# A change to a kernel

A Trainium2 kernel in Tile. Each change is traced through the code before it is run; then its result is given, and at the end why.

## The inputs

From the reference program:

~~~python
kernel_name = 'mk_conv_seq_d2_conv_nhwc256_111516'
def setup_inputs(seed: int = 0):
    np.random.seed(seed)
    _w = jnp.asarray
    def _rec_inputs():
        import jax
        import jax.numpy as jnp
        _gk = jax.random.key(seed)
        x = -0.0005207 + 1.001 * jax.random.normal(jax.random.fold_in(_gk, 1), (8, 32, 32, 256), jnp.float32)
        return x
    x = _rec_inputs()
    def _L0_conv_setup():
        import jax, jax.numpy as jnp
        import numpy as np
        N_CHANNELS = 256
        N_HEADS = 4
        key = jax.random.key(seed)
        k_x, k_qkv, k_out, k_b = jax.random.split(key, 4)
        C, h = (N_CHANNELS, N_HEADS)
        x = jax.random.normal(k_x, (8, 32, 32, C), dtype=jnp.float32)
        W_qkv = jax.random.normal(k_qkv, (C, h * C * 3), dtype=jnp.float32) * C ** (-0.5)
        W_out = jax.random.normal(k_out, (h * C, C), dtype=jnp.float32) * (h * C) ** (-0.5)
        b_out = jnp.zeros((C,), dtype=jnp.float32)
        return {'x': x, 'W_qkv': W_qkv, 'W_out': W_out, 'b_out': b_out}
    _L0_conv_all = _L0_conv_setup()
    _L0_conv_in = {k: v for k, v in _L0_conv_all.items() if k in ('W_qkv', 'W_out', 'b_out', )}
    del _L0_conv_all
    def _L1_conv_setup():
        import jax, jax.numpy as jnp
        import numpy as np
        key = jax.random.key(seed)
        ks = jax.random.split(key, 8)
        B, H, W, C = (4, 64, 64, 256)
        Ck = C // 8
        x = jax.random.normal(ks[0], (B, H, W, C), dtype=jnp.float32)
        Wf = jax.random.normal(ks[1], (C, Ck), dtype=jnp.float32) * (1.0 / np.sqrt(C))
        Wg = jax.random.normal(ks[2], (C, Ck), dtype=jnp.float32) * (1.0 / np.sqrt(C))
        Wh = jax.random.normal(ks[3], (C, C), dtype=jnp.float32) * (1.0 / np.sqrt(C))
        bf = jnp.zeros((Ck,), dtype=jnp.float32)
        bg = jnp.zeros((Ck,), dtype=jnp.float32)
        bh = jnp.zeros((C,), dtype=jnp.float32)
        gamma = jax.random.normal(ks[4], (), dtype=jnp.float32) * 0.1
        return {'x': x, 'Wf': Wf, 'bf': bf, 'Wg': Wg, 'bg': bg, 'Wh': Wh, 'bh': bh, 'gamma': gamma}
    _L1_conv_all = _L1_conv_setup()
    _L1_conv_in = {k: v for k, v in _L1_conv_all.items() if k in ('Wf', 'bf', 'Wg', 'bg', 'Wh', 'bh', 'gamma', )}
    del _L1_conv_all
    return {
        "x": x,
        "L0_conv_W_qkv": _L0_conv_in["W_qkv"],
        "L0_conv_W_out": _L0_conv_in["W_out"],
        "L0_conv_b_out": _L0_conv_in["b_out"],
        "L1_conv_Wf": _L1_conv_in["Wf"],
        "L1_conv_bf": _L1_conv_in["bf"],
        "L1_conv_Wg": _L1_conv_in["Wg"],
        "L1_conv_bg": _L1_conv_in["bg"],
        "L1_conv_Wh": _L1_conv_in["Wh"],
        "L1_conv_bh": _L1_conv_in["bh"],
        "L1_conv_gamma": _L1_conv_in["gamma"],
    }
~~~

## The kernel

This version passes the check below.

~~~python
from contextlib import ExitStack
from functools import partial
import concourse.bass as bass
import concourse.tile as tile
from concourse import mybir
from concourse.bass import ts
from concourse import bass_isa
from concourse.masks import make_identity
from concourse._compat import with_exitstack
F32 = mybir.dt.float32
AF = mybir.ActivationFunctionType
ALU = mybir.AluOpType
AX = mybir.AxisListType
PSUM = bass.MemoryType.PSUM
P = 128
@with_exitstack
def kernel_body(
    ctx: ExitStack,
    tc: tile.TileContext,
    x: bass.AP,
    w_qkv: bass.AP,
    w_out: bass.AP,
    b_out: bass.AP,
    w_f: bass.AP,
    b_f: bass.AP,
    w_g: bass.AP,
    b_g: bass.AP,
    w_h: bass.AP,
    b_h: bass.AP,
    gamma: bass.AP,
    out: bass.AP,
):
    nc = tc.nc
    B, H, W, C = x.shape
    N = H * W
    HEADS = w_qkv.shape[1] // (3 * C)
    CK = w_f.shape[1]
    CC = C // P
    NT = N // P
    NB = 512
    NBLK = N // NB
    HT = NB // P
    CV = C + 4
    SCALE = C ** (-0.5)
    x_v = x.rearrange("b h w c -> b (h w) c").rearrange("b (k p t) c -> b p k (t c)", p=P, t=HT)
    out_v = out.rearrange("b h w c -> b (h w) c").rearrange("b (k p t) c -> b p k (t c)", p=P, t=HT)
    const = ctx.enter_context(tc.tile_pool(name="const", bufs=1))
    sb1 = ctx.enter_context(tc.tile_pool(name="sb1", bufs=1))
    sb2 = ctx.enter_context(tc.tile_pool(name="sb2", bufs=2))
    sb3 = ctx.enter_context(tc.tile_pool(name="sb3", bufs=3))
    HB = NB // 2
    HN = N // 2
    small = ctx.enter_context(tc.tile_pool(name="small", bufs=8))
    ps_s = ctx.enter_context(tc.tile_pool(name="ps_s", bufs=4, space=PSUM))
    ps_m = ctx.enter_context(tc.tile_pool(name="ps_m", bufs=2, space=PSUM))
    ps_a = ctx.enter_context(tc.tile_pool(name="ps_a", bufs=2, space=PSUM))
    ctx.enter_context(tc.manual_schedule(engines={mybir.EngineType.PE}))
    rows = {}
    def load_x(b):
        t = sb2.tile([P, NT, C], F32, tag="rows", name=f"x_{b}")
        for k in range(NBLK):
            nc.sync.dma_start(
                t[:, ts(k, HT), :].rearrange("p t c -> p (t c)"), x_v[b][:, k, :]
            )
        rows[b] = t
    load_x(0)
    ident = const.tile([P, P], F32, tag="ident", name="ident")
    make_identity(nc, ident)
    wqkv_v = w_qkv.rearrange("(cc p) d -> p cc d", p=P)
    wout_v = w_out.rearrange("(k p) c -> p k c", p=P)
    wh_sb = const.tile([P, CC, C], F32, tag="wh", name="wh_sb")
    wfg_sb = const.tile([P, CC, P], F32, tag="wfg", name="wfg_sb")
    bout_sb = const.tile([P, C], F32, tag="bout", name="bout_sb")
    bfg_sb = const.tile([P, 1], F32, tag="bfg", name="bfg_sb")
    bh_sb = const.tile([P, C], F32, tag="bh", name="bh_sb")
    gamma_sb = const.tile([P, 1], F32, tag="gamma", name="gamma_sb")
    def load_rest():
        with nc.allow_non_contiguous_dma(reason="small bias vectors, loaded once"):
            nc.sync.dma_start(bout_sb, b_out.partition_broadcast(P))
            for r in range(P // CK):
                w, bias = (w_f, b_f) if r < P // CK // 2 else (w_g, b_g)
                nc.sync.dma_start(
                    wfg_sb[:, :, ts(r, CK)], w.rearrange("(cc p) k -> p cc k", p=P)
                )
                nc.sync.dma_start(bfg_sb[ts(r, CK), :], bias.unsqueeze(1))
            nc.sync.dma_start(wh_sb, w_h.rearrange("(cc p) d -> p cc d", p=P))
            nc.sync.dma_start(bh_sb, b_h.partition_broadcast(P))
            nc.sync.dma_start(gamma_sb, gamma.partition_broadcast(P))
        nc.vector.tensor_scalar(bh_sb, bh_sb, gamma_sb, None, ALU.mult)
    def copy_on(i, dst, src):
        if i % 2 == 0:
            nc.vector.tensor_copy(dst, src)
        else:
            nc.scalar.copy(dst, src)
    folded = {}
    weights = {}
    wblocks = {}
    def load_weights(pair):
        t = sb3.tile([P, NT, NB], F32, tag="s", name=f"w_{pair}").rearrange("p j i -> p (j i)")
        nw, no = CC * 3 * C, CC * C
        for i in range(2):
            h = 2 * pair + i
            w = t[:, i * nw : (i + 1) * nw].rearrange("p (c d) -> p c d", c=CC)
            wo = t[:, 2 * nw + i * no : 2 * nw + (i + 1) * no].rearrange(
                "p (c d) -> p c d", c=CC
            )
            nc.scalar.dma_start(w, wqkv_v[:, :, ts(h, 3 * C)])
            nc.scalar.dma_start(wo, wout_v[:, ts(h, CC), :])
            weights[h] = w, wo
    def sum_a(eng, sums, a11, a12, a21, a22):
        s1, s2, s3, s4 = sums
        eng.tensor_tensor(s1, a21, a22, ALU.add)
        eng.tensor_tensor(s2, s1, a11, ALU.subtract)
        eng.tensor_tensor(s3, a11, a21, ALU.subtract)
        eng.tensor_tensor(s4, a12, s2, ALU.subtract)
    def sum_b(eng, sums, b11, b12, b21, b22):
        t2, t3, t4 = sums
        eng.tensor_tensor(t3, b22, b12, ALU.subtract)
        eng.tensor_tensor(b12, b12, b11, ALU.subtract)
        eng.tensor_tensor(t2, b22, b12, ALU.subtract)
        eng.tensor_tensor(t4, b21, t2, ALU.subtract)
    def seven(name, parts, operands, outs, after=None):
        banks, sbs = {}, {}
        def bank(k):
            banks[k] = ps_s.tile([P, NB], F32, tag="ps", name=f"ps{k}_{name}")
        def product(k, number, first=False):
            for i in range(parts):
                lhsT, rhs = operands(number, i)
                nc.tensor.matmul(
                    banks[k][:, ts(i, NB // parts)],
                    lhsT=lhsT,
                    rhs=rhs,
                    start=first and i == 0,
                    stop=True,
                    skip_group_check=True,
                )
        def scratch(k):
            sbs[k] = sb2.tile([P, NB], F32, tag=k, name=f"{k}_{name}")
            return sbs[k]
        def shaped(ap):
            return ap.rearrange("p (k i) -> p k i", k=parts)
        def add(dst, k, other):
            nc.vector.tensor_tensor(dst, shaped(banks[k]), shaped(other), ALU.add)
        def one():
            for k, number in (("x", 1), ("y", 6), ("z", 5)):
                bank(k)
                product(k, number, True)
            nc.scalar.copy(scratch("e1"), banks["x"])
            add(shaped(scratch("u2")), "y", sbs["e1"])
        def two():
            product("x", 2)
            product("y", 7)
            nc.scalar.copy(outs["11"](), shaped(banks["x"]))
            add(shaped(scratch("u3")), "y", sbs["e1"])
            add(outs["22"](), "z", sbs["u3"])
        def three():
            product("y", 4)
            product("z", 3)
            add(outs["21"](), "y", sbs["e1"])
            add(outs["12"](), "z", sbs["u2"])
            if after is not None:
                after()
        return [one, two, three]
    def fold_weights(h):
        wT = []
        folded[h] = []
        def turn(i, what):
            w, _ = weights[h]
            pt = ps_m.tile([P, NB], F32, tag="pm", name=f"pw{what}_{h}")
            for d in range(CC):
                for c in range(CC):
                    nc.tensor.transpose(
                        pt[:, d * C + c * P : d * C + (c + 1) * P],
                        w[:, c, i * C + d * P : i * C + (d + 1) * P],
                        ident,
                    )
            t = sb2.tile([P, NB], F32, tag=("e1", "u2", "u3")[i], name=f"w{what}T_{h}")
            copy_on(i, t, pt)
            wT.append(t.rearrange("p (d c) -> p d c", d=CC))
        def multiply(i, what):
            wqT, wkT, wvT = wT
            pm = ps_m.tile([P, NB], F32, tag="pm", name=f"p{what}_{h}")
            for c in range(CC):
                for d in range(CC):
                    nc.tensor.matmul(
                        pm[:, ts(c, C)],
                        lhsT=(wqT, wvT)[i][:, d, ts(c, P)],
                        rhs=wkT[:, d, :] if i == 0 else weights[h][1][:, d, :],
                        start=(d == 0),
                        stop=(d == CC - 1),
                    )
            t = const.tile([P, CC, C], F32, tag=f"{what}{h}", name=f"{what}{h}")
            copy_on(i, t.rearrange("p c e -> p (c e)"), pm)
            folded[h].append(t)
            if i == 0:
                sums = const.tile([P, 3, P], F32, tag=f"wt{h}", name=f"wt{h}")
                blocks = [t[:, c, ts(e, P)] for c in range(CC) for e in range(CC)]
                sum_b(nc.gpsimd, [sums[:, k, :] for k in range(3)], *blocks)
                b11, b12, b21, b22 = blocks
                wblocks[h] = dict(
                    zip((1, 2, 3, 4, 5, 6, 7), (b11, b21, b22, sums[:, 2, :], b12,
                                                sums[:, 0, :], sums[:, 1, :]))
                )
        tasks = [partial(turn, i, what) for i, what in enumerate(("q", "k", "v"))]
        tasks += [partial(multiply, i, what) for i, what in enumerate(("wqk", "wvo"))]
        return tasks
    xT_of, xblocks = {}, {}
    def transpose_rows(b, layer):
        def task(k, c):
            if (b, layer) not in xT_of:
                xT_of[b, layer] = sb2.tile([P, CC, N], F32, tag="xT", name=f"x{layer}T_{b}")
            pt = ps_m.tile([P, NB], F32, tag="pm", name=f"px{layer}_{b}_{k}_{c}")
            for t in range(HT):
                nc.tensor.transpose(
                    pt[:, ts(t, P)], rows[b][:, k * HT + t, ts(c, P)], ident
                )
            copy_on(c, xT_of[b, layer][:, c, ts(k, NB)], pt)
            if layer == 0 and (k, c) == (NBLK - 1, CC - 1):
                xT = xT_of[b, 0]
                sums = sb2.tile([P, 4, HN], F32, tag="xs", name=f"xs_{b}")
                a11, a12, a21, a22 = [xT[:, c, ts(k, HN)] for k in range(2) for c in range(CC)]
                s1, s2, s3, s4 = [sums[:, i, :] for i in range(4)]
                sum_a(nc.gpsimd, (s1, s2, s3, s4), a11, a12, a21, a22)
                xblocks[b] = dict(
                    zip((1, 2, 3, 4, 5, 6, 7), (a11, a12, s4, a22, s1, s2, s3))
                )
        return [partial(task, k, c) for k in range(NBLK) for c in range(CC)]
    def project_T(name, w, width, src, evacuate):
        def task(k, d):
            m = min(P, width - d * P)
            pm = ps_m.tile([P, NB], F32, tag="pm", name=f"pm_{name}_{d}_{k}")
            for c in range(CC):
                nc.tensor.matmul(
                    pm[:m],
                    lhsT=w()[:, c, d * P : d * P + m],
                    rhs=src()[:, c, ts(k, NB)],
                    start=(c == 0),
                    stop=(c == CC - 1),
                )
            evacuate(d, k, pm[:m])
        return [
            partial(task, k, d) for k in range(NBLK) for d in range((width + P - 1) // P)
        ]
    def project_rows(name, w, src, evacuate):
        def task(t2):
            pm = ps_m.tile([P, NB], F32, tag="pm", name=f"pr_{name}_{t2}")
            for j in range(2):
                for c in range(CC):
                    nc.tensor.matmul(
                        pm[:, ts(j, C)],
                        lhsT=src()[:, c, ts(2 * t2 + j, P)],
                        rhs=w()[:, c, :],
                        start=(c == 0),
                        stop=(c == CC - 1),
                    )
            evacuate(t2, pm.rearrange("p (t c) -> p t c", c=C))
        return [partial(task, t2) for t2 in range(NT // 2)]
    def values_tile(name):
        v = sb2.tile([P, NT, CV], F32, tag="v", name=name)
        nc.gpsimd.memset(v[:, :, C : C + 1], 1.0)
        return v
    class Layer0:
        scale = SCALE
        def __init__(self, b, h):
            self.b, self.h, self.name = b, h, f"{b}_{h}"
            self.s = {}
        def early(self):
            return transpose_rows(self.b, 0) if self.h == 0 else []
        def queries(self):
            b, h = self.b, self.h
            def quarter(d, k):
                if d == 0 and k == 0:
                    self.q = sb2.tile([P, CC, N], F32, tag="q", name=f"q_{self.name}")
                return self.q[:, d, ts(k, HN)].unsqueeze(1)
            def after():
                sums = sb2.tile([P, 3, NBLK, HB], F32, tag="qs", name=f"qs_{self.name}")
                q = self.q.rearrange("p c (k e i) -> p c e k i", k=NBLK, e=2)
                blocks = [q[:, c, e] for c in range(CC) for e in range(2)]
                sum_b(nc.gpsimd, [sums[:, k] for k in range(3)], *blocks)
                b11, b12, b21, b22 = blocks
                self.blocks = dict(
                    zip((1, 2, 3, 4, 5, 6, 7),
                        (b11, b21, b22, sums[:, 2], b12, sums[:, 0], sums[:, 1]))
                )
            return seven(
                f"q_{self.name}", 1,
                lambda number, i: (wblocks[h][number], xblocks[b][number]),
                {
                    "11": lambda: quarter(0, 0), "12": lambda: quarter(1, 0),
                    "21": lambda: quarter(0, 1), "22": lambda: quarter(1, 1),
                },
                after,
            )
        def scores(self, blk):
            n = f"{self.name}_{blk}"
            half = NT // 2
            soft = Softmax(self, blk)
            tasks = []
            for g in range(0, half, 2):
                def out(j, e, g=g):
                    return soft.tile()[:, j * half + g : j * half + g + 2, ts(e, HB)]
                tasks += seven(
                    f"{n}_{g}", 2,
                    lambda number, i, g=g: (
                        xblocks[self.b][number][:, ts(g + i, P)],
                        self.blocks[number][:, blk, :],
                    ),
                    {
                        "11": partial(out, 0, 0), "12": partial(out, 0, 1),
                        "21": partial(out, 1, 0), "22": partial(out, 1, 1),
                    },
                    partial(soft.have, [(g, g + 2), (half + g, half + g + 2)]),
                )
            return tasks
        def store_v(self, t2, pm):
            v = self.v[:, 2 * t2 : 2 * t2 + 2, :C]
            if self.h == 0:
                nc.vector.tensor_tensor(
                    v, pm, bout_sb.unsqueeze(1).broadcast_to([P, 2, C]), ALU.add
                )
            else:
                copy_on(t2, v, pm)
        def values(self):
            def start():
                self.v = values_tile(f"v_{self.name}")
            return [start] + project_rows(
                f"v_{self.name}", lambda: folded[self.h][1], lambda: xT_of[self.b, 0],
                self.store_v,
            )
        def done(self, blk):
            pass
    class Layer1:
        scale = 1.0
        def __init__(self, b):
            self.b, self.name = b, f"{b}_l1"
            self.s = {}
        def store_fg(self, d, k, pm):
            low, high, n = slice(0, P // 2), slice(P // 2, P), ts(k, NB)
            for dst, own, other in ((self.f, low, high), (self.g, high, low)):
                nc.scalar.activation(dst[own, n], pm[own], AF.Identity, bias=bfg_sb[own])
                nc.vector.tensor_copy(dst[other, n], dst[own, n])
        def early(self):
            return transpose_rows(self.b, 1)
        def queries(self):
            b = self.b
            def start():
                self.f = sb1.tile([P, N], F32, tag="f", name=f"f_{b}")
                self.g = sb1.tile([P, N], F32, tag="g", name=f"g_{b}")
            return [start] + project_T(
                f"fg_{b}", lambda: wfg_sb, P, lambda: xT_of[b, 1], self.store_fg
            )
        def values(self):
            def start():
                self.v = values_tile(f"v_{self.name}")
            return [start] + project_rows(
                f"v_{self.name}", lambda: wh_sb, lambda: xT_of[self.b, 1],
                lambda t2, pm: nc.vector.scalar_tensor_tensor(
                    self.v[:, 2 * t2 : 2 * t2 + 2, :C], pm, gamma_sb,
                    bh_sb.unsqueeze(1).broadcast_to([P, 2, C]), ALU.mult, ALU.add,
                ),
            )
        def scores(self, blk):
            n = f"{self.name}_{blk}"
            four = P // CK
            soft = Softmax(self, blk)
            def task(j0):
                pms = []
                for r in range(four):
                    pm = ps_s.tile([P, NB], F32, tag="ps", name=f"ps_{n}_{j0 + r}")
                    nc.tensor.matmul(
                        pm,
                        lhsT=self.f[ts(r, CK), ts(j0 + r, P)],
                        rhs=self.g[ts(r, CK), ts(blk, NB)],
                        start=True,
                        stop=True,
                    )
                    pms.append(pm)
                for r, pm in enumerate(pms):
                    nc.scalar.copy(soft.tile()[:, j0 + r, :], pm)
                soft.have([(j0, j0 + 2), (j0 + 2, j0 + four)])
            return [partial(task, j0) for j0 in range(0, NT, four)]
        def done(self, blk):
            nc.sync.dma_start(
                out_v[self.b][:, blk, :],
                rows[self.b][:, ts(blk, HT), :].rearrange("p t c -> p (t c)"),
            )
    class Softmax:
        def __init__(self, a, blk):
            self.a, self.blk, self.n = a, blk, f"{a.name}_{blk}"
            self.m = []
        def tile(self):
            if self.blk not in self.a.s:
                self.a.s[self.blk] = sb3.tile([P, NT, NB], F32, tag="s", name=f"s_{self.n}")
            return self.a.s[self.blk]
        def have(self, pairs):
            s, m, n = self.tile(), self.m, self.n
            t = sb1.tile([P, 2, NB], F32, tag=f"m{len(m)}", name=f"m{len(m)}_{n}")
            nc.vector.tensor_tensor(t, *[s[:, lo:hi, :] for lo, hi in pairs], ALU.max)
            m.append(t)
            if len(m) < 2:
                return
            nc.vector.tensor_tensor(m[0], m[0], m[1], ALU.max)
            smax = sb2.tile([P, NB], F32, tag="smax", name=f"smax_{n}")
            nc.vector.tensor_tensor(smax, m[0][:, 0, :], m[0][:, 1, :], ALU.max)
            cmax = sb2.tile([P, NB], F32, tag="cmax", name=f"cmax_{n}")
            nc.gpsimd.partition_all_reduce(cmax, smax, P, bass_isa.ReduceOp.max)
            for k in range(4):
                part = s[:, ts(k, NT // 4), :]
                nc.vector.tensor_tensor(
                    part, part, cmax.unsqueeze(1).broadcast_to([P, NT // 4, NB]),
                    ALU.subtract,
                )
                nc.scalar.activation(part, part, AF.Exp, scale=self.a.scale)
    def values(a, blk):
        def task(ti):
            p, v = a.s[blk], a.v
            pm = ps_a.tile([P, NB], F32, tag="pa", name=f"pa_{a.name}_{blk}_{ti}")
            for j in range(NT):
                nc.tensor.matmul(
                    pm[:, : C + 1],
                    lhsT=p[:, j, ts(ti, P)],
                    rhs=v[:, j, : C + 1],
                    start=(j == 0),
                    stop=(j == NT - 1),
                )
            r = small.tile([P, 1], F32, tag="r", name=f"r_{a.name}_{blk}_{ti}")
            nc.vector.reciprocal(r, pm[:, C : C + 1])
            acc = rows[a.b][:, blk * HT + ti, :]
            nc.vector.scalar_tensor_tensor(acc, pm[:, :C], r, acc, ALU.mult, ALU.add)
            if ti == HT - 1:
                a.done(blk)
        return [partial(task, ti) for ti in range(HT)]
    def weave(*lists):
        at = [((i + 0.5) / len(l), k, t) for k, l in enumerate(lists) for i, t in enumerate(l)]
        for _, _, t in sorted(at, key=lambda x: x[:2]):
            t()
    order = []
    for b in range(B):
        for h in range(HEADS):
            order.append(Layer0(b, h))
            if b > 0 and h == (1 if b < B - 1 else HEADS - 1):
                order.append(Layer1(b - 1))
    final = Layer1(B - 1)
    load_weights(0)
    load_rest()
    load_weights(1)
    first = order[0]
    weave(first.early() + fold_weights(0) + fold_weights(1) + first.queries())
    due = []
    for i, a in enumerate(order):
        nxt = order[i + 1] if i + 1 < len(order) else None
        if isinstance(a, Layer0) and a.h == HEADS - 1 and a.b + 1 < B:
            load_x(a.b + 1)
        early, queries = ([], []) if nxt is None else (nxt.early(), nxt.queries())
        if i == 0:
            early = [t for h in range(2, HEADS) for t in fold_weights(h)]
        own = a.values()
        for blk in range(NBLK):
            main = a.scores(blk)
            fill = [values(*due.pop(0)) if len(due) == 2 else []]
            n = len(own) // NBLK
            fill.append(own[n:] if blk else own[:n])
            if blk == 0:
                fill.append(early)
            elif isinstance(nxt, Layer0):
                n = len(main) // 2
                main = main[:n] + queries + main[n:]
            else:
                fill.append(queries)
            weave(main, *fill)
            due.append((a, blk))
    weave(values(*due[0]), final.early() + final.queries())
    weave([t for blk in range(NBLK) for t in final.scores(blk)], final.values())
    weave(values(*due[1]))
    for blk in range(NBLK):
        weave(values(final, blk))
_INS = [
    "x",
    "L0_conv_W_qkv", "L0_conv_W_out", "L0_conv_b_out",
    "L1_conv_Wf", "L1_conv_bf", "L1_conv_Wg", "L1_conv_bg",
    "L1_conv_Wh", "L1_conv_bh", "L1_conv_gamma",
]
_OUTS = [((8, 32, 32, 256), "float32")]
def kernel(**inputs):
    import numpy as _np
    import concourse.bacc as _bacc
    import concourse.tile as _tile
    from concourse import mybir as _mybir
    from concourse.bass_utils import run_bass_kernel_spmd as _run
    nc = _bacc.Bacc("TRN2", target_bir_lowering=False, num_devices=1)
    arrays, args = {}, []
    for name in _INS:
        a = _np.ascontiguousarray(inputs[name])
        arrays[f"in_{name}_dram"] = a
        args.append(nc.dram_tensor(f"in_{name}_dram", a.shape, _mybir.dt.from_np(a.dtype), kind="ExternalInput").ap())
    for i, (shape, dtype) in enumerate(_OUTS):
        dt = _mybir.dt.from_np(_np.dtype(dtype))
        args.append(nc.dram_tensor(f"out_{i}_dram", shape, dt, kind="ExternalOutput").ap())
    with _tile.TileContext(nc) as tc:
        kernel_body(tc, *args)
    r = _run(nc, [arrays], core_ids=[0])
    got = tuple(r.results[0][f"out_{i}_dram"] for i in range(len(_OUTS)))
    return got[0]
~~~

## The check

Each version is built for the chip and then run in the instruction-level simulator with its race detector on. The run must end, and the outputs must be finite and agree with the reference within bounds. A version can fail by a data race, a semaphore race, a deadlock, NaN or inf, wrong values, a read of memory that it has not written, or a refusal by the build. The simulator fills memory that was never written with NaN and refuses most reads of bytes that still belong to an earlier tile. Tile gives a tile its slot at its first write; tiles of one tag take their slots in the order in which the code first writes them, while other ready work may be reordered; a deadlock over slots is found when the kernel is built.

## Change 1, to the kernel above

~~~diff
--- before.py
+++ after.py
@@ -54,7 +54,9 @@
     ps_s = ctx.enter_context(tc.tile_pool(name="ps_s", bufs=4, space=PSUM))
     ps_m = ctx.enter_context(tc.tile_pool(name="ps_m", bufs=2, space=PSUM))
     ps_a = ctx.enter_context(tc.tile_pool(name="ps_a", bufs=2, space=PSUM))
-    ctx.enter_context(tc.manual_schedule(engines={mybir.EngineType.PE}))
+    ctx.enter_context(tc.manual_schedule(
+            engines={mybir.EngineType.PE, mybir.EngineType.DVE, mybir.EngineType.Activation}
+        ))
     rows = {}
     def load_x(b):
         t = sb2.tile([P, NT, C], F32, tag="rows", name=f"x_{b}")
@@ -107,18 +109,24 @@
             nc.scalar.dma_start(w, wqkv_v[:, :, ts(h, 3 * C)])
             nc.scalar.dma_start(wo, wout_v[:, ts(h, CC), :])
             weights[h] = w, wo
-    def sum_a(eng, sums, a11, a12, a21, a22):
+    def sum_a(sums, a11, a12, a21, a22):
+        tt = nc.vector.tensor_tensor
         s1, s2, s3, s4 = sums
-        eng.tensor_tensor(s1, a21, a22, ALU.add)
-        eng.tensor_tensor(s2, s1, a11, ALU.subtract)
-        eng.tensor_tensor(s3, a11, a21, ALU.subtract)
-        eng.tensor_tensor(s4, a12, s2, ALU.subtract)
-    def sum_b(eng, sums, b11, b12, b21, b22):
+        return [
+            partial(tt, s1, a21, a22, ALU.add),
+            partial(tt, s2, s1, a11, ALU.subtract),
+            partial(tt, s3, a11, a21, ALU.subtract),
+            partial(tt, s4, a12, s2, ALU.subtract),
+        ]
+    def sum_b(sums, b11, b12, b21, b22):
+        tt = nc.vector.tensor_tensor
         t2, t3, t4 = sums
-        eng.tensor_tensor(t3, b22, b12, ALU.subtract)
-        eng.tensor_tensor(b12, b12, b11, ALU.subtract)
-        eng.tensor_tensor(t2, b22, b12, ALU.subtract)
-        eng.tensor_tensor(t4, b21, t2, ALU.subtract)
+        return [
+            partial(tt, t3, b22, b12, ALU.subtract),
+            partial(tt, b12, b12, b11, ALU.subtract),
+            partial(tt, t2, b22, b12, ALU.subtract),
+            partial(tt, t4, b21, t2, ALU.subtract),
+        ]
     def seven(name, parts, operands, outs, after=None):
         banks, sbs = {}, {}
         def bank(k):
@@ -162,7 +170,7 @@
                 after()
         return [one, two, three]
     def fold_weights(h):
-        wT = []
+        wT, hold = [], []
         folded[h] = []
         def turn(i, what):
             w, _ = weights[h]
@@ -174,7 +182,10 @@
                         w[:, c, i * C + d * P : i * C + (d + 1) * P],
                         ident,
                     )
-            t = sb2.tile([P, NB], F32, tag=("e1", "u2", "u3")[i], name=f"w{what}T_{h}")
+            if i != 1:
+                t2 = sb1.tile([P, N], F32, tag="fg"[i // 2], name=f"w{what}T_{h}")
+                hold.append(t2)
+            t = hold[-1][:, ts(i % 2, NB)]
             copy_on(i, t, pt)
             wT.append(t.rearrange("p (d c) -> p d c", d=CC))
         def multiply(i, what):
@@ -195,7 +206,8 @@
             if i == 0:
                 sums = const.tile([P, 3, P], F32, tag=f"wt{h}", name=f"wt{h}")
                 blocks = [t[:, c, ts(e, P)] for c in range(CC) for e in range(CC)]
-                sum_b(nc.gpsimd, [sums[:, k, :] for k in range(3)], *blocks)
+                for piece in sum_b([sums[:, k, :] for k in range(3)], *blocks):
+                    piece()
                 b11, b12, b21, b22 = blocks
                 wblocks[h] = dict(
                     zip((1, 2, 3, 4, 5, 6, 7), (b11, b21, b22, sums[:, 2, :], b12,
@@ -220,7 +232,8 @@
                 sums = sb2.tile([P, 4, HN], F32, tag="xs", name=f"xs_{b}")
                 a11, a12, a21, a22 = [xT[:, c, ts(k, HN)] for k in range(2) for c in range(CC)]
                 s1, s2, s3, s4 = [sums[:, i, :] for i in range(4)]
-                sum_a(nc.gpsimd, (s1, s2, s3, s4), a11, a12, a21, a22)
+                for piece in sum_a((s1, s2, s3, s4), a11, a12, a21, a22):
+                    piece()
                 xblocks[b] = dict(
                     zip((1, 2, 3, 4, 5, 6, 7), (a11, a12, s4, a22, s1, s2, s3))
                 )
@@ -276,13 +289,15 @@
                 sums = sb2.tile([P, 3, NBLK, HB], F32, tag="qs", name=f"qs_{self.name}")
                 q = self.q.rearrange("p c (k e i) -> p c e k i", k=NBLK, e=2)
                 blocks = [q[:, c, e] for c in range(CC) for e in range(2)]
-                sum_b(nc.gpsimd, [sums[:, k] for k in range(3)], *blocks)
+                self.pieces = sum_b([sums[:, k] for k in range(3)], *blocks)
                 b11, b12, b21, b22 = blocks
                 self.blocks = dict(
                     zip((1, 2, 3, 4, 5, 6, 7),
                         (b11, b21, b22, sums[:, 2], b12, sums[:, 0], sums[:, 1]))
                 )
-            return seven(
+            def piece(k):
+                self.pieces[k]()
+            return [partial(piece, k) for k in range(4)], seven(
                 f"q_{self.name}", 1,
                 lambda number, i: (wblocks[h][number], xblocks[b][number]),
                 {
@@ -346,7 +361,7 @@
             def start():
                 self.f = sb1.tile([P, N], F32, tag="f", name=f"f_{b}")
                 self.g = sb1.tile([P, N], F32, tag="g", name=f"g_{b}")
-            return [start] + project_T(
+            return [], [start] + project_T(
                 f"fg_{b}", lambda: wfg_sb, P, lambda: xT_of[b, 1], self.store_fg
             )
         def values(self):
@@ -384,6 +399,11 @@
                 out_v[self.b][:, blk, :],
                 rows[self.b][:, ts(blk, HT), :].rearrange("p t c -> p (t c)"),
             )
+    pieces = []
+    def taken():
+        p = list(pieces)
+        pieces.clear()
+        return p
     class Softmax:
         def __init__(self, a, blk):
             self.a, self.blk, self.n = a, blk, f"{a.name}_{blk}"
@@ -404,13 +424,18 @@
             nc.vector.tensor_tensor(smax, m[0][:, 0, :], m[0][:, 1, :], ALU.max)
             cmax = sb2.tile([P, NB], F32, tag="cmax", name=f"cmax_{n}")
             nc.gpsimd.partition_all_reduce(cmax, smax, P, bass_isa.ReduceOp.max)
-            for k in range(4):
-                part = s[:, ts(k, NT // 4), :]
-                nc.vector.tensor_tensor(
-                    part, part, cmax.unsqueeze(1).broadcast_to([P, NT // 4, NB]),
-                    ALU.subtract,
-                )
-                nc.scalar.activation(part, part, AF.Exp, scale=self.a.scale)
+            parts = [s[:, ts(k, NT // 4), :] for k in range(4)]
+            def piece(k):
+                if k < 4:
+                    nc.vector.tensor_tensor(
+                        parts[k], parts[k], cmax.unsqueeze(1).broadcast_to([P, NT // 4, NB]),
+                        ALU.subtract,
+                    )
+                if k > 0:
+                    nc.scalar.activation(
+                        parts[k - 1], parts[k - 1], AF.Exp, scale=self.a.scale
+                    )
+            pieces.extend(partial(piece, k) for k in range(5))
     def values(a, blk):
         def task(ti):
             p, v = a.s[blk], a.v
@@ -445,35 +470,39 @@
     load_rest()
     load_weights(1)
     first = order[0]
-    weave(first.early() + fold_weights(0) + fold_weights(1) + first.queries())
+    sums, queries = first.queries()
+    weave(first.early() + fold_weights(0) + fold_weights(1) + queries + sums)
     due = []
     for i, a in enumerate(order):
         nxt = order[i + 1] if i + 1 < len(order) else None
         if isinstance(a, Layer0) and a.h == HEADS - 1 and a.b + 1 < B:
             load_x(a.b + 1)
-        early, queries = ([], []) if nxt is None else (nxt.early(), nxt.queries())
+        early = [] if nxt is None else nxt.early()
+        sums, queries = ([], []) if nxt is None else nxt.queries()
         if i == 0:
             early = [t for h in range(2, HEADS) for t in fold_weights(h)]
         own = a.values()
         for blk in range(NBLK):
             main = a.scores(blk)
-            fill = [values(*due.pop(0)) if len(due) == 2 else []]
+            fill = [values(*due.pop(0)) if len(due) == 2 else [], taken()]
             n = len(own) // NBLK
             fill.append(own[n:] if blk else own[:n])
             if blk == 0:
                 fill.append(early)
             elif isinstance(nxt, Layer0):
-                n = len(main) // 2
+                n = len(main) // 3
                 main = main[:n] + queries + main[n:]
+                fill.append([lambda: None] * 5 + sums)
             else:
                 fill.append(queries)
             weave(main, *fill)
             due.append((a, blk))
-    weave(values(*due[0]), final.early() + final.queries())
-    weave([t for blk in range(NBLK) for t in final.scores(blk)], final.values())
-    weave(values(*due[1]))
-    for blk in range(NBLK):
-        weave(values(final, blk))
+    _, queries = final.queries()
+    weave(values(*due[0]), final.early() + queries, taken())
+    weave(final.scores(0), values(*due[1]), final.values())
+    weave(final.scores(1), taken())
+    weave(values(final, 0), taken())
+    weave(values(final, 1))
 _INS = [
     "x",
     "L0_conv_W_qkv", "L0_conv_W_out", "L0_conv_b_out",
~~~

### Trace

1. The hunks, in order. Constants: N=1024, CC=2, NT=8, NB=512, NBLK=2, HT=4, HB=256, HN=512, HEADS=4.
- `manual_schedule`: DVE and Activation join PE.
- `sum_a`, `sum_b`: move from GpSimd to `nc.vector.tensor_tensor` and return four partials; tags `xs`, `wt{h}`, `qs`, and `b12` in place.
- `fold_weights`: adds `hold`.
- `turn`: the transposed weights leave tags `e1/u2/u3` for `sb1` tags `f`, `g`, shape [P, 1024].
- `multiply`, `transpose_rows`: run the four partials at once.
- `Layer0.queries`: stores `self.pieces`, returns (4 sum tasks, 3 `seven` tasks).
- `Layer1.queries`: returns `[]` plus the old list.
- `pieces`, `taken`: a deferred task list.
- `Softmax.have`: subtract and Exp on `s` become five deferred pieces, of which 0–3 read `cmax`.
- Driver: unpacks the pairs, adds `taken()`, changes `len(main) // 2` to `// 3`, appends five no-ops plus `sums`, rewrites the tail. Touches tag `ps` (bufs=4), `e1/u2/u3`, `s`, `v`.

2. Sums on DVE. All operands are fp32 SBUF views starting at partition 0, so both inputs start in one quadrant. The Trainium skill, in "VectorE: DVE Perf Modes", ties its two-instruction hang to inputs that start in different quadrants, which is not the case for these. The partial lists keep the old order: `t3` reads `b12` before `b12` is overwritten, then `t2`, then `t4`. In `multiply` and `transpose_rows` the loop `for piece in ...: piece()` emits them where the old calls stood.

3. `turn`. For i=0, `"fg"[0]` gives tag `f` and `ts(0, NB)`, columns 0–511. For i=1 no tile is made, and `hold[-1][:, ts(1, NB)]` is columns 512–1023 of the same tile. For i=2, `"fg"[1]` gives `g`, columns 0–511. Each view is filled by `copy_on(i, t, pt)` before `multiply` reads it; the upper half of `g` is never read. With bufs=1, does head 1's `f` wait on later work? Head 0's last reader is `multiply(0)`, which stands before head 1's `turn(0)` in the list. The same holds for heads 2 and 3. The shape equals that of `self.f`, so SBUF does not grow.

4. Is `self.pieces` set before `piece(k)` runs? In the first weave the list is `queries + sums`, so `after` runs first. In the loop, `scores` yields 2 × 3 = 6 tasks (g=0, 2), and `main` becomes 9 tasks with the queries at indices 2, 3, 4. The query's `three` sits at 4.5/9 = 0.5. The fill has 9 entries, with the sums at 5.5/9 = 0.61 up to 0.94. All four follow `after`, and all precede the next weave, where `nxt.scores(0)` reads `qs`.

5. Deferred softmax. `taken()` is called while `fill` is built, before `weave` runs this block's `have`. So block n's pieces run in weave n+1. `values(*due.pop(0))` fires at `len(due) == 2`, which is weave n+2. Pieces 0–3 subtract on parts 0–3, and pieces 1–4 apply Exp to parts 0–3, each after its subtract. `cmax` has two slots: cmax of block n is read during weave n+1, cmax n+1 takes the other slot, cmax n+2 comes after the last read of n. Tag `s` holds n, n−1, n−2, three tiles in three slots.

6. Where does `n = len(main) // 3` cut? Before, n=3 placed the queries between two whole `seven` groups. Now n=2, and `main` is: g0.one, g0.two, q.one, q.two, q.three, g0.three, g2.one, g2.two, g2.three. The query group sits inside the g=0 group. The question is whether four `ps` slots hold both.

7. Lifetimes of the `ps` tiles in one `seven`.
- `x`: first written in `one`, last read in `two` by `nc.scalar.copy(outs["11"](), shaped(banks["x"]))`.
- `y`: written again in `three` by `product("y", 4)`, last read by `add(outs["21"](), "y", sbs["e1"])`.
- `z`: written again in `three` by `product("z", 3)`, last read by `add(outs["12"](), "z", sbs["u2"])`.
Each tile is [128, 512] fp32, one bank, and the pool is `ps_s` with `bufs=4`.

8. First trip that meets the cut: i=0, blk=1, `a` = Layer0(0,0), `nxt` = Layer0(0,1).
- g0.one writes x, y, z: three slots in use, as the earlier groups drain.
- g0.two frees x after the ACT copy; y and z remain. Two slots are free.
- q.one loops over `(("x", 1), ("y", 6), ("z", 5))`. x′ takes a slot and y′ takes the last one. Live: y, z, x′, y′.
- z′ needs a fifth slot at its first matmul.

9. Can any of the four be released first?
- x′ is written again by `product("x", 2)` in q.two, after the z′ matmul in code order. y′ lives to q.three.
- y and z need the matmuls of g0.three, which the code issues after all of q.one, q.two and q.three.
- The fill tasks use `pm` and `pa`, never `ps`, so they free nothing.
The body of `manual_schedule` is not printed. The call names PE, DVE and Activation as the engines taken out of automatic ordering, which leaves the order of `weave`. In that order the z′ matmul stands ahead of `product("y", 4)` on PE, and the Trainium skill, in "TensorE: Matmul & The Clock Gate", states that matmuls start and end in program order. The cycle: z′ waits for a slot, the slot waits for the release of y or z, that waits for g0.three's matmuls, and those wait behind z′.

10. DVE closes the same cycle a second way. q.two's `add(outs["22"](), "z", sbs["u3"])` reads z′ and is issued before g0.three's adds, which are the last readers of y and z. q.two's release of x′ is blocked on PE as in step 9.

11. Scratch tags at the cut. `e1` and `u2` of g0 live to g0.three, and the query's copies take the second of two slots. `u3` of g0 is finished in `two`. These fit; only `ps` overflows.

12. Tail. The last entry of `order` is Layer1(6), so `due` holds its blocks 0 and 1. Block 1's pieces run in the first tail weave and its values in the second. `final.scores(0)` pieces run beside `scores(1)`, then `values(final, 0)` runs beside block 1's pieces, then `values(final, 1)`. `final.values()` fills `v` two weaves before its first read, in the slot not held by Layer1(6). Empty lists add nothing to `at`, so the division by `len(l)` is never evaluated for them.

13. Weighing. Steps 2–5, 11 and 12 close on printed lines, and tracing raises no Python error. Steps 8–10 give five live `ps` tiles against four slots at i=0, blk=1, independent of timing and repeated whenever `nxt` is a Layer0. A deadlock over slots is found when the kernel is built, so nothing in the simulator is met earlier. The forecast is a deadlock at the first matmul into the query group's `z` bank.

Verdict before the run: it deadlocks (chance of passing: 4 in 100).

### Result

The version deadlocked.

~~~text
DeadlockException: Deadlock detected!
Tile v_0_2_845 (needed by I-846, InstMemset from kernel.py::273) is waiting for a slot of tag 'v' of pool 'sb2' (bufs=2); all of that tag's slots are held by v_0_0_287, v_0_1_553.
Tile x_2_2552 (needed by I-2553, InstDMACopy from kernel.py::64) is waiting for a slot of tag 'rows' of pool 'sb2' (bufs=2); all of that tag's slots are held by x_0_81, x_1_1102.
Tile psz_q_0_1_435 (needed by I-436, InstMatmult from kernel.py::137) is waiting for a slot of tag 'ps' of pool 'ps_s' (bufs=4); all of that tag's slots are held by psx_q_0_1_431, psy_0_0_1_0_405, psy_q_0_1_433, psz_0_0_1_0_408.
If the tiles on a line above must be live at the same time, raise bufs= for their tag or give some of them another tag.
  line 528, in kernel: with _tile.TileContext(nc) as tc:
~~~

## Trying a fix

Steps 6 and 8 to 10 found it: `psz_q_0_1_435` is the z′ tile, refused because `ps` holds x′, y′ and g0's `psy_0_0_1_0_405` and `psz_0_0_1_0_408`. The repair tried here cuts `main` only between whole `seven` groups, with `after` still ahead of the sums.

~~~diff
--- before.py
+++ after.py
@@ -491,5 +491,5 @@
                 fill.append(early)
             elif isinstance(nxt, Layer0):
-                n = len(main) // 3
+                n = len(main) // 6 * 3
                 main = main[:n] + queries + main[n:]
                 fill.append([lambda: None] * 5 + sums)
~~~

Six tasks give n=3, a group boundary. The query's `three` and the first sum tie at 5.5/9, and list index 0 puts `main` first. Layer1's two tasks keep n=0, with `three` at 2.5/5; plain `// 2` would put it at 3.5/5, after the first sum. The `v` and `rows` waits should clear once PE moves. The other tags and the tail fit on a recount; a hidden fault in the longer deferred softmax is the remaining risk. Chance of passing: 88 in 100.

The patched version passed the check.

The run confirms that the moved splice removes the deadlock and that the `v` and `rows` waits clear with it; the patched version was not run on a chip. The patch cures the fault: for six tasks `n` is 3, between whole groups, and for two it stays 0. It gives up only the one-place-earlier start of the queries beside a Layer0. The tie at 5.5/9 and the deferred softmax passed together.

## Why change 1 failed

The deciding rule comes from the code and the message: all `ps` tiles live at once in issue order must fit `bufs=4`. One `seven` group keeps y and z until its `three`, so a second group may start only after the first one's `three` has been issued. Before the change, `// 2` protected these lines: it gave 3 for a Layer0's six tasks and 1 for a Layer1's two, each between whole groups or tasks.

On a chip. The build stops while the instructions are being ordered, so no program exists and nothing reaches a chip.

The trace in hindsight. One claim in step 13 does not hold: the overlap is not repeated "whenever `nxt` is a Layer0", but only when `a` is a Layer0 as well. When `a` is a Layer1, `scores` yields 2 tasks, `len(main) // 3` is 0, and the query group stands whole ahead of them. Step 4's count of 6 tasks likewise holds only for a Layer0; its conclusion stands for a Layer1 too. Steps 6 to 9 decided it. Step 9 rested on the unprinted body of `manual_schedule`, taking PE to keep the order of `weave`; the message agrees with that reading. Step 10's second cycle on DVE rests on the same unprinted body, and the message does not confirm it. The patched version keeps the lines checked in steps 2, 3, 5 and 12 and passes, which supports those closures for the check. Step 11's scratch overlap at the old cut was not run to its end in either version.

To carry over. When a change moves the index at which one task list is spliced into another, compute the index for every kind of list that reaches the line and check whether it cuts a group whose tiles live across its tasks. If it does, count for each shared tag the tiles live at the cut, together with those that the spliced list holds at once, against `bufs`.
